# A change to a kernel

A Trainium2 kernel in Tile for eight cores. Each change is traced through the code before it is run; then its result is given, and at the end why.

## The inputs

From the reference program:

~~~python
kernel_name = 'mk_flamingo_gated_d1_seqx_r8_376c1c'
~~~

The reference program's inputs, by name, type and shape, before any split over the cores:

~~~text
x: bfloat16 [4, 256, 256]
ctx_512: bfloat16 [4, 256, 64]
g_xattn: bfloat16 [1]
g_ffn: bfloat16 [1]
L0_xattn_Wq: bfloat16 [2048, 256]
L0_xattn_w_kc_q: bfloat16 [16, 128, 192]
L0_xattn_w_kc_kv: bfloat16 [16, 128, 64]
L0_xattn_W_qr: bfloat16 [16, 192, 64]
L0_xattn_W_kr: bfloat16 [16, 64, 64]
L0_xattn_Wo: bfloat16 [256, 2048]
L0_ffn_in_gamma: bfloat16 [256]
L0_ffn_in_beta: bfloat16 [256]
L0_ffn_agg_w: bfloat16 [256, 256]
L0_ffn_agg_b: bfloat16 [256]
L0_ffn_pn_gamma: bfloat16 [256]
L0_ffn_pn_beta: bfloat16 [256]
L0_ffn_d1_w: bfloat16 [256, 1024]
L0_ffn_d1_b: bfloat16 [1024]
L0_ffn_d2_w: bfloat16 [1024, 256]
L0_ffn_d2_b: bfloat16 [256]
L0_ffn_bc_w: bfloat16 [256, 256]
L0_ffn_bc_b: bfloat16 [256]
L0_ffn_gate_w: bfloat16 [256, 256]
L0_ffn_gate_b: bfloat16 [256]
L0_ffn_out_gamma: bfloat16 [256]
L0_ffn_out_beta: bfloat16 [256]
~~~

## The kernel

This version passes the check below.

~~~python
import numpy as np
import ml_dtypes
from concourse import mybir
import concourse.bass as bass
BF = mybir.dt.bfloat16
F32 = mybir.dt.float32
AF = mybir.ActivationFunctionType
AX = mybir.AxisListType
ALU = mybir.AluOpType
GRP = [list(range(8))]
def input_shard_spec():
    c8 = ("core_a", "core_b", "hbm")
    return {
        "x": (("core_a", "core_b"), "hbm", None),
        "L0_xattn_Wq": (c8, None),
        "L0_xattn_w_kc_q": (c8, None, None),
        "L0_xattn_w_kc_kv": (c8, None, None),
        "L0_xattn_W_qr": (c8, None, None),
        "L0_xattn_W_kr": (c8, None, None),
        "L0_xattn_Wo": (None, c8),
    }
def _consts():
    inv = 1.0 / 10000.0 ** (np.arange(0, 64, 2, dtype=np.float32) / np.float32(64))
    fr = np.arange(256, dtype=np.float32)[:, None] * inv[None, :].astype(np.float32)
    sin = np.repeat(np.sin(fr), 2, axis=-1)
    cos = np.repeat(np.cos(fr), 2, axis=-1)
    sin[:, :32] *= -1.0
    big = np.concatenate([cos.reshape(128, 128), sin.reshape(128, 128)], axis=1)
    return np.ascontiguousarray(big.astype(ml_dtypes.bfloat16))
def kernel(tc, ins, outs):
    nc = tc.nc
    V, S, P, T, Y = nc.vector, nc.scalar, nc.gpsimd, nc.tensor, nc.sync
    out = outs[0]
    ctab = nc.inline_tensor(_consts(), name="ctab")
    def nosync(later, earlier):
        tc.add_manual_dep(later.ins, earlier.ins.name,
                          mybir.DependencyInfo(mybir.DependencyClass.NoSync, mybir.DependencyReason.DATA),
                          reason="order")
    with tc.sbuf_pool(name="sb", bufs=1) as sb, tc.psum_pool(name="pw", bufs=3) as pw, \
            tc.psum_pool(name="pe", bufs=3) as pe, tc.psum_pool(name="px", bufs=2) as px:
        def t_(shape, dt, name):
            return sb.tile(shape, dt, name=name)
        xo = t_([128, 256], BF, "xo")
        cst = t_([128, 256], BF, "cst")
        idt = t_([128, 128], BF, "idt")
        wq = t_([128, 2, 256], BF, "wq")
        kcq = t_([128, 2, 192], BF, "kcq")
        wqr = t_([96, 2, 2, 64], BF, "wqr")
        wkr = t_([64, 2, 64], BF, "wkr")
        kv = t_([128, 8, 64], BF, "kv")
        wo = t_([128, 2, 256], BF, "wo")
        kckv = t_([128, 2, 64], BF, "kckv")
        vecs = t_([128, 256], BF, "vecs")
        gb = t_([128, 2], BF, "gb")
        aggw = t_([128, 2, 256], BF, "aggw")
        gatew = t_([128, 2, 256], BF, "gatew")
        bcw = t_([128, 2, 256], BF, "bcw")
        d1 = t_([128, 2, 1024], BF, "d1")
        d2 = t_([128, 8, 256], BF, "d2")
        w2 = lambda n: ins["L0_ffn_" + n].rearrange("(c p) f -> p c f", p=128)
        ident = idt[:]
        cos = cst[:, 0:128].rearrange("p (c d) -> p c d", c=2)
        sin = cst[:, 128:256].rearrange("p (c d) -> p c d", c=2)
        mhalf = t_([128, 2], F32, "mhalf")
        eps0 = t_([128, 1], F32, "eps0")
        id8 = t_([128, 128], BF, "id8")
        onesb = t_([128, 128], BF, "onesb")
        kTd = t_([128, 1024], BF, "kTd")
        kvd = t_([128, 8, 66], BF, "kvd")
        wqrT = t_([128, 2, 96], BF, "wqrT")
        wkrT = t_([128, 2, 64], BF, "wkrT")
        qlz = t_([128, 4, 32], BF, "qlz")
        tt = t_([128, 2, 3], BF, "tt")
        er = t_([128, 3, 3], BF, "er")
        k3 = t_([128, 3], BF, "k3")
        sg3 = t_([128, 2, 3], F32, "sg3")
        tg = t_([128, 2], F32, "tg")
        warm = t_([128, 4], F32, "warm")
        xlg = t_([128, 2], BF, "xlg")
        xag = t_([128, 256], BF, "xag")
        xlall = t_([128, 8, 2], BF, "xlall")
        xall = t_([128, 8, 256], BF, "xall")
        vall = t_([128, 8, 256], BF, "vall")
        plall = t_([128, 8, 2], F32, "plall")
        cxall = t_([128, 8, 128], BF, "cxall")
        fall = t_([128, 8, 256], BF, "fall")
        def rstd_of(var_ap, eps, name):
            if eps:
                ve = t_([128, 1], F32, name + "_ve")
                V.tensor_scalar_add(ve[:], var_ap, eps)
                var_ap = ve[:]
            r = t_([128, 1], F32, name + "_r")
            P.tensor_tensor(r[:], var_ap, mhalf[:, 0:1], op=ALU.pow)
            return r
        ET = mybir.EngineType
        with tc.collective(replica_groups=GRP, sems=9,
                           shared_outs=[xlall[:], xall[:], vall[:], plall[:], cxall[:], fall[:]]) as cc:
          with tc.manual_schedule(engines={ET.PE, ET.Activation, ET.DVE, ET.Pool, ET.SP}):
            s_l, s_x, s_p, s_v, s_c, *s_f = cc.sems
            row = lambda n, a=1: ins[n].rearrange("(a b) -> a b", a=a)
            Y.dma_start(out=xo[:], in_=ins["x"][0])
            S.dma_start(out=wq[:], in_=ins["L0_xattn_Wq"].rearrange("(h k) d -> k h d", k=128))
            Y.dma_start(out=wqr[:].rearrange("p h c r -> p h (c r)"),
                        in_=ins["L0_xattn_W_qr"].rearrange("h (p c) r -> p h (c r)", c=2))
            S.dma_start(out=kcq[:], in_=ins["L0_xattn_w_kc_q"].rearrange("h k q -> k h q"))
            Y.dma_start(out=wkr[:], in_=ins["L0_xattn_W_kr"].rearrange("h d r -> d h r"))
            Y.dma_start(out=cst[:], in_=ctab[:, :])
            Y.dma_start(out=wo[:], in_=ins["L0_xattn_Wo"].rearrange("(c p) k -> p c k", p=128))
            Y.dma_start(out=kckv[:], in_=ins["L0_xattn_w_kc_kv"].rearrange("h k d -> k h d"))
            Y.dma_start(out=gb[:, 0:1], in_=row("g_xattn").to_broadcast([128, 1]))
            Y.dma_start(out=gb[:, 1:2], in_=row("g_ffn").to_broadcast([128, 1]))
            V.memset(warm[:], 0.5)
            V.memset(eps0[:], 1e-5)
            V.memset(onesb[:], 1.0)
            P.memset(ident, 0.0)
            P.affine_select(out=ident, in_=ident, compare_op=ALU.not_equal, fill=1.0, base=0,
                            pattern=[[-1, 128]], channel_multiplier=1)
            P.dma_start(out=kv[:].rearrange("p (b c) d -> p b c d", c=2),
                        in_=ins["ctx_512"].rearrange("b (p c) d -> p b c d", c=2))
            V.memset(vecs[:], 0.0)
            V.memset(mhalf[:], -0.5)
            V.memset(kvd[:, :, 64:66], 1.0)
            V.memset(wkrT[:], 0.0)
            V.memset(qlz[:], 0.0)
            V.memset(tt[:], 1.0 / 256.0)
            V.memset(tt[:, :, 2:3], -1.0)
            V.memset(er[:], 0.0)
            P.memset(k3[:], 1.0 / 256.0)
            P.memset(k3[:, 2:3], -1.0 / 256.0)
            P.memset(sg3[:], 1.0 / 512.0)
            P.memset(sg3[:, :, 0:1], 1.0 / 256.0)
            P.memset(sg3[:, :, 2:3], -1.0 / 512.0)
            for i, e in enumerate((256e-11 / (1.0 + 1e-6), 256e-6, 1e-6)):
                hi = float(np.float32(e).astype(ml_dtypes.bfloat16))
                V.memset(er[0:1, i, 0:1], hi)
                V.memset(er[32:33, i, 0:1], e - hi)
            def busy(n, pool=pw, tag="w", cols=512):
                pd = pool.tile([128, cols], F32, name="pd", tag=tag)
                for _ in range(n):
                    T.matmul(pd[:], onesb[:], onesb[:].unsqueeze(1).to_broadcast([128, cols // 128, 128]), start=True, stop=True)
            vec_names = ["in_gamma", "in_beta", "agg_b", "pn_gamma", "pn_beta", "d2_b", "bc_b", "gate_b", "out_gamma", "out_beta"]
            def load_vec(eng, i):
                eng.dma_start(out=vecs[i:i + 1, :], in_=row("L0_ffn_" + vec_names[i]))
            for i in (0, 1, 2, 3, 4, 5):
                load_vec(Y, i)
            Y.dma_start(out=vecs[10:14, :], in_=row("L0_ffn_d1_b", 4))
            for i in (6, 7, 8, 9):
                load_vec(Y, i)
            Y.dma_start(out=gatew[:], in_=w2("gate_w"))
            Y.dma_start(out=bcw[:], in_=w2("bc_w"))
            busy(7)
            st = t_([128, 6], F32, "st")
            V.bn_stats(st[:], xo[:])
            mv = t_([128, 2], F32, "mv")
            V.bn_aggr(mv[:], st[:])
            sd0 = t_([128, 1], F32, "sd0")
            S.activation(sd0[:], mv[:, 1:2], AF.Sqrt, bias=eps0[:, 0:1])
            r0 = t_([128, 1], F32, "r0")
            V.reciprocal(r0[:], sd0[:])
            S.activation(warm[:, 0:1], warm[:, 3:4], AF.Tanh)
            pxl = pw.tile([128, 2], F32, name="pxl", tag="w")
            for c in range(2):
                T.matmul(pxl[:, c:c + 1], xo[:, c * 128:(c + 1) * 128], ident[:, 127:128], start=True, stop=True)
            pwr = px.tile([128, 2, 128], BF, name="pwr", tag="x")
            for c in range(2):
                for h in range(2):
                    T.transpose(pwr[h * 64:(h + 1) * 64, c, 0:96], wqr[:, h, c, :], ident[0:96, 0:96])
            x0 = t_([128, 256], BF, "x0")
            V.tensor_scalar(x0[:], xo[:], mv[:, 0:1], r0[:, 0:1], op0=ALU.subtract, op1=ALU.mult)
            pxt = px.tile([128, 2, 128], BF, name="pxt", tag="x")
            for c in range(2):
                T.transpose(pxt[:, c, :], x0[:, c * 128:(c + 1) * 128], ident)
            tcs = t_([128, 8, 64], BF, "tcs")
            tsn = t_([128, 8, 64], BF, "tsn")
            kv4 = kv[:].rearrange("p (b c) d -> p b c d", c=2)
            ts4 = tsn[:].rearrange("p (b c) d -> p b c d", c=2)
            bc4 = lambda a, lo, hi: a[:, :, lo:hi].unsqueeze(1).to_broadcast([128, 4, 2, hi - lo])
            V.tensor_copy(wqrT[:], pwr[:, :, 0:96])
            V.tensor_copy(xag[:], pxt[:].rearrange("p c f -> p (c f)"))
            n = cc.remote_dma_broadcast_einops(xall[:], xag[:], remote_sem=s_x, repeat="R p f -> S p R f")
            cc.wait_inc(s_x, n, acquire=[xall[:]])
            V.tensor_copy(xlg[:], pxl[:])
            n = cc.remote_dma_broadcast_einops(xlall[:], xlg[:], remote_sem=s_l, repeat="R p f -> S p R f")
            cc.wait_inc(s_l, n, acquire=[xlall[:]])
            P.tensor_scalar_mul(id8[:], ident, 0.125)
            P.dma_start(out=d1[:], in_=w2("d1_w"))
            P.dma_start(out=d2[:], in_=w2("d2_w"))
            P.dma_start(out=aggw[:], in_=w2("agg_w"))
            xv = xall[:].rearrange("p r (c f) -> p r c f", c=2)
            pa = [pw.tile([96, 2, 256], F32, name=f"pa{qc}", tag="w") for qc in range(2)]
            a1 = t_([96, 2, 2, 256], BF, "a1")
            def A1(qc):
                for h in range(2):
                    T.matmul(pa[qc][:, h, :], kcq[:, h, qc:192:2], wq[:, h, :], start=True, stop=True)
                S.copy(a1[:, qc], pa[qc][:])
            pkr = pe.tile([128, 64], BF, name="pkr", tag="e")
            T.transpose(pkr[:], wkr[:].rearrange("d h r -> d (h r)"), ident[0:64, 0:64])
            A1(0)
            A1(1)
            for h in range(2):
                V.tensor_copy(wkrT[h * 64:(h + 1) * 64, h, :], pkr[h * 64:(h + 1) * 64, :])
            V.tensor_mul(ts4[:, :, :, 0:32], kv4[:, :, :, 32:64], bc4(sin, 0, 32))
            V.tensor_mul(ts4[:, :, :, 32:64], kv4[:, :, :, 0:32], bc4(sin, 32, 64))
            pw2 = px.tile([96, 2, 128], F32, name="pw2", tag="x")
            for qc in range(2):
                T.matmul(pw2[:, qc, :], wqrT[:, qc, :], wkrT[:].rearrange("p h d -> p (h d)"), start=True, stop=True)
            V.tensor_mul(tcs[:].rearrange("p (b c) d -> p b c d", c=2), kv4, bc4(cos, 0, 64))
            w2s = t_([96, 2, 128], BF, "w2s")
            V.tensor_copy(w2s[:], pw2[:])
            for i in range(2):
                V.tensor_add(kvd[:, i * 4:(i + 1) * 4, 0:64], tcs[:, i * 4:(i + 1) * 4], tsn[:, i * 4:(i + 1) * 4])
            pwt = pe.tile([128, 2, 2, 128], BF, name="pwt", tag="e")
            for h in range(2):
                for oc in range(2):
                    T.transpose(pwt[:, h, oc, :], wo[:, oc, h * 128:(h + 1) * 128], ident)
            woT = t_([128, 2, 256], BF, "woT")
            S.copy(woT[:], pwt[:].rearrange("p h o f -> p h (o f)"))
            pq = px.tile([128, 2, 128], F32, name="pq", tag="x")
            for c in range(2):
                for h in range(2):
                    for qc in range(2):
                        T.matmul(pq[:, c, h * 64:(h + 1) * 64], a1[:, qc, h, c * 128:(c + 1) * 128],
                                 w2s[:, qc, h * 64:(h + 1) * 64], start=(qc == 0), stop=(qc == 1))
            qf = t_([128, 2, 128], BF, "qf")
            S.copy(qf[:], pq[:])
            S.activation(tg[:], gb[:], AF.Tanh)
            pkt = [pe.tile([128, 512], BF, name=f"pkt{i}", tag="e") for i in range(2)]
            pv = pe.tile([128, 256], F32, name="pv", tag="e")
            for i in range(8):
                if i == 4:
                    for h in range(2):
                        T.matmul(pv[h * 64:(h + 1) * 64, :], kckv[:, h, :], woT[:, h, :], start=True, stop=True)
                for g in range(2):
                    T.transpose(pkt[i // 4][g * 64:(g + 1) * 64, i % 4 * 128:(i % 4 + 1) * 128], kvd[:, i, 0:64], ident)
            vf = t_([128, 256], BF, "vf")
            S.activation(vf[:], pv[:], AF.Copy, scale=tg[:, 0:1])
            V.tensor_copy(kTd[:, 0:512], pkt[0][:])
            V.tensor_copy(kTd[:, 512:1024], pkt[1][:])
            qT = t_([128, 1024], BF, "qT")
            def Q(b, pool, tag, hold=False):
                pqt = pool.tile([128, 2, 128], F32, name="pqt", tag=tag)
                for c in range(2):
                    T.matmul(pqt[:], qf[:, c, :], xv[:, 2 * b:2 * b + 2, c, :], start=(c == 0), stop=(c == 1))
                evac = lambda: S.copy(qT[:, b * 256:(b + 1) * 256], pqt[:].rearrange("p a b -> p (a b)"))
                return evac if hold else evac()
            E = t_([128, 8, 2, 256], BF, "E")
            nm = t_([128, 4, 2, 2], BF, "nm")
            psc, pst = {}, {}
            def phase(ms=(), xs=()):
                for b, h in ms:
                    psc[b, h] = pw.tile([128, 2, 256], F32, name=f"psc{h}", tag="w")
                for b, h in xs:
                    pool, tag = (pw, "w") if (b, h) == (3, 1) else (pe, "e")
                    pst[b, h] = pool.tile([128, 2, 256], F32, name=f"pst{h}", tag=tag)
                for u in range(2):
                    for b, h in ms:
                        hd = slice(h * 64, (h + 1) * 64)
                        T.matmul(psc[b, h][:, u, :], qT[hd, (2 * b + u) * 128:(2 * b + u + 1) * 128],
                                 kTd[hd, b * 256:(b + 1) * 256], start=True, stop=True)
                    for b, h in xs:
                        hd = slice(h * 64, (h + 1) * 64)
                        T.matmul(pst[b, h][:, u, :], kTd[hd, b * 256 + u * 128:b * 256 + (u + 1) * 128],
                                 qT[hd, b * 256:(b + 1) * 256], start=(u == 0), stop=False)
            def Mv(b, h):
                V.tensor_reduce(nm[:, b, h, :], psc[b, h][:], axis=AX.X, op=ALU.max, negate=True)
            def Xe(b, h):
                for u in range(2):
                    T.matmul(pst[b, h][:, :, u * 128:(u + 1) * 128], nm[:, b, h, u:u + 1].to_broadcast([128, 128]),
                             ident.unsqueeze(1).to_broadcast([128, 2, 128]), start=False, stop=(u == 1))
                S.activation(E[:, 2 * b + h], pst[b, h][:], AF.Exp)
            cxn = t_([128, 8, 128], BF, "cxn")
            ctx = {}
            def N1p(b, pool=pw, tag="w"):
                pcx = pool.tile([128, 2, 2, 65], F32, name="pcx", tag=tag)
                for u in range(2):
                    for h in range(2):
                        for k in range(2):
                            T.matmul(pcx[:, u, h, :], E[:, 2 * b + h, k, u * 128:(u + 1) * 128], kvd[:, 2 * b + k, 0:65],
                                     start=(k == 0), stop=(k == 1))
                ctx[b] = pcx
            rb = [t_([128, 2, 2, 1], F32, f"rb{b}") for b in range(4)]
            def N1r(b):
                V.reciprocal(rb[b][:], ctx[b][:, :, :, 64:65])
            def N1m(b):
                cn = t_([128, 2, 2, 64], BF, f"cn{b}")
                V.tensor_mul(cn[:], ctx[b][:, :, :, 0:64], rb[b][:].to_broadcast([128, 2, 2, 64]))
                ctx[b] = cn
            def N1a(b):
                cn = t_([128, 2, 2, 64], BF, f"cn{b}")
                for u in range(2):
                    for h in range(2):
                        S.activation(cn[:, u, h, :], ctx[b][:, u, h, 0:64], AF.Copy, scale=rb[b][:, u, h, :])
                ctx[b] = cn
            def N2(b):
                pct = pe.tile([128, 2, 128], BF, name="pct", tag="e")
                for u in range(2):
                    T.transpose(pct[:, u, :], ctx[b][:, u].rearrange("p h d -> p (h d)"), ident)
                ctx[b] = pct
            def N3(b, eng=V):
                (S.copy if eng is S else V.tensor_copy)(cxn[:, 2 * b:2 * b + 2, :], ctx[b][:])
            pl_ = px.tile([128, 4], F32, name="pql", tag="x")
            for c in range(2):
                T.matmul(pl_[:], qf[:, c, :], xv[:, 1:8:2, c, 127], start=(c == 0), stop=(c == 1))
            V.tensor_copy(qlz[0:64, :, 0:1], pl_[0:64, :].unsqueeze(2))
            V.tensor_copy(qlz[64:128, :, 1:2], pl_[64:128, :].unsqueeze(2))
            Q(0, pw, "w")
            Q(1, pw, "w")
            Q2 = Q(2, px, "x", True)
            psl = px.tile([128, 256], F32, name="psl", tag="x")
            for b in range(4):
                T.matmul(psl[b * 32:(b + 1) * 32, :], qlz[:, b, :], kTd[:, b * 256:(b + 1) * 256], start=True, stop=True)
            phase(ms=((0, 0), (0, 1)))
            phase(ms=((1, 1),), xs=((0, 0),))
            phase(xs=((0, 1),))
            Q2()
            nml = t_([128, 1], F32, "nml")
            V.tensor_reduce(nml[:], psl[:], axis=AX.X, op=ALU.max, negate=True)
            el = t_([128, 256], BF, "el")
            S.activation(el[:], psl[:], AF.Exp, bias=nml[:, 0:1])
            Mv(0, 0)
            pet = px.tile([128, 2, 128], BF, name="pet", tag="x")
            for k in range(2):
                T.transpose(pet[:, k, :], el[:, k * 128:(k + 1) * 128], ident)
            elT = t_([128, 2, 2, 4], BF, "elT")
            S.copy(elT[:].rearrange("p k h b -> p k b h"),
                   pet[:].rearrange("p k (b j) -> p k b j", j=32)[:, :, :, 0:2])
            Xe(0, 0)
            Mv(0, 1)
            Mv(1, 1)
            Q3 = Q(3, px, "x", True)
            Q3()
            pcl = px.tile([128, 12], F32, name="pcl", tag="x")
            for k in range(2):
                T.matmul(pcl[:, 4:12], onesb[:], elT[:, k].rearrange("p h b -> p (h b)"), start=(k == 0), stop=(k == 1))
            for h in range(2):
                for b in range(4):
                    for k in range(2):
                        T.matmul(pcl[h * 64:(h + 1) * 64, b:b + 1], kvd[:, 2 * b + k, 0:64], elT[:, k, h, b:b + 1],
                                 start=(k == 0), stop=(k == 1))
            rl = t_([128, 4], F32, "rl")
            for h in range(2):
                V.reciprocal(rl[h * 64:(h + 1) * 64, :], pcl[h * 64:(h + 1) * 64, 4 + 4 * h:8 + 4 * h])
            cl = t_([128, 4], BF, "cl")
            V.tensor_mul(cl[:], pcl[:, 0:4], rl[:])
            phase(ms=((1, 0),), xs=((1, 1),))
            phase(ms=((2, 1),), xs=((1, 0),))
            Mv(1, 0)
            Mv(2, 1)
            ppl = px.tile([128, 2, 4], F32, name="ppl", tag="x")
            for c in range(2):
                T.matmul(ppl[:, c, :], id8[:], xlall[:, 1:8:2, c], start=True, stop=False)
                T.matmul(ppl[:, c, :], vf[:, c * 128:(c + 1) * 128], cl[:], start=False, stop=True)
            pls = t_([128, 8, 2], F32, "pls")
            S.copy(pls[:].rearrange("p (b u) c -> p b u c", u=2),
                   ppl[:].rearrange("p c b -> p b c").unsqueeze(2).to_broadcast([128, 4, 2, 2]))
            n = cc.remote_dma_broadcast_einops(plall[:], pls[:], remote_sem=s_p, rearrange="R p S f -> S p R f")
            cc.wait_inc(s_p, n, acquire=[plall[:]])
            n = cc.remote_dma_broadcast_einops(vall[:], vf[:], remote_sem=s_v, repeat="R p f -> S p R f")
            cc.wait_inc(s_v, n, acquire=[vall[:]])
            Xe(0, 1)
            Xe(1, 1)
            phase(ms=((2, 0),))
            pvc = px.tile([128, 2, 128], BF, name="pvc", tag="x")
            for c in range(2):
                T.transpose(pvc[:, c, :], vecs[:, c * 128:(c + 1) * 128], ident)
            vcb = t_([128, 2, 16], BF, "vcb")
            vcf = t_([128, 2, 16], F32, "vcf")
            vgb = t_([128, 2, 2, 2], BF, "vgb")
            S.copy(vcb[:], pvc[:, :, 0:16])
            S.copy(vcf[:], vcb[:])
            S.activation(vgb[:, :, 0, :], vcb[:, :, 0:2], AF.Copy, scale=16.0)
            S.activation(vgb[:, :, 1, :], vcb[:, :, 3:5], AF.Copy, scale=16.0)
            Mv(2, 0)
            Xe(1, 0)
            phase(ms=((3, 1),), xs=((2, 1),))
            phase(ms=((3, 0),), xs=((2, 0),))
            Xe(2, 1)
            def ln_sums(which=1):
                ps = px.tile([128, 3], F32, name="pss", tag="x")
                T.matmul(ps[:], onesb[:], er[:, which, :], start=True, stop=False)
                for c in range(2):
                    T.matmul(ps[:], tt[:, c, 0:1].to_broadcast([128, 128]), tt[:, c, :], start=False, stop=(c == 1))
                return ps
            def ln_v(ps, name):
                v = t_([128, 1], F32, name + "v")
                V.tensor_scalar(v[:], ps[:, 1:2], ps[:, 2:3], ps[:, 0:1], op0=ALU.mult, op1=ALU.add)
                return v
            def ln_rstd(ps, name):
                return rstd_of(ln_v(ps, name)[:], 0.0, name)
            th = [t_([128, 2], F32, f"th{k}") for k in range(4)]
            tcg = [t_([128, 2], BF, f"tcg{k}") for k in range(4)]
            step = {}
            def K_in(k):
                V.tensor_mul(tcg[k][:], th[k][:], vgb[:, :, 1, 0])
            def K_stats(k, ps):
                r = ln_rstd(ps, f"k{k}")
                thb = t_([128, 2], F32, f"thb{k}")
                V.tensor_add(thb[:], th[k][:], vcf[:, :, 5])
                step[k] = [r[:, 0:1], thb, ps]
            def K_up(k):
                pu = px.tile([128, 8], F32, name="pu", tag="x")
                for j in range(8):
                    for c in range(2):
                        T.matmul(pu[:, j:j + 1], d1[:, c, j * 128:(j + 1) * 128], tcg[k][:, c:c + 1], start=(c == 0), stop=(c == 1))
                step[k].append(pu)
            def K_mid(k):
                ps, pu = step[k][2:4]
                uc = t_([128, 8], F32, f"uc{k}")
                V.scalar_tensor_tensor(uc[:], ncg[:], ps[:, 1:2], pu[:], op0=ALU.mult, op1=ALU.add)
                step[k].append(uc)
            def K_act(k):
                hh = t_([128, 8], F32, f"hh{k}")
                V.scalar_tensor_tensor(hh[:], step[k][4][:], step[k][0], c0[:], op0=ALU.mult, op1=ALU.add)
                step[k].append(hh)
            def K_gelu(k):
                gg = t_([128, 8], BF, f"gg{k}")
                S.activation(gg[:], step[k][5][:], AF.Gelu)
                step[k].append(gg)
            def K_down(k, between=lambda: None):
                thb, gg = step[k][1], step[k][6]
                pdl = px.tile([128, 2], F32, name="pdl", tag="x")
                for c in range(2):
                    for j in range(8):
                        T.matmul(pdl[:, c:c + 1], d2[:, j, c * 128:(c + 1) * 128], gg[:, j:j + 1], start=(j == 0), stop=(j == 7))
                V.tensor_add(tt[:, :, 0], pdl[:], thb[:])
                if k < 3:
                    V.tensor_add(th[k + 1][:], pdl[:], thb[:])
                    between()
                    if k < 2:
                        K_in(k + 1)
            lnf = float(1.0 / np.sqrt(1.0 + 1e-6))
            yl = t_([128, 2], F32, "yl")
            with nc.allow_low_precision("matmul operand"):
                V.tensor_reduce(tt[:, :, 0], plall[:].rearrange("p r c -> p c r"), axis=AX.X, op=ALU.add)
            V.tensor_reduce(yl[:], plall[:].rearrange("p r c -> p c r"), axis=AX.X, op=ALU.add)
            Mv(3, 1)
            ps = ln_sums(0)
            sv = ln_v(ps, "s")
            yg = t_([128, 2], BF, "yg")
            V.scalar_tensor_tensor(yg[:], yl[:], lnf, vgb[:, :, 0, 0], op0=ALU.mult, op1=ALU.mult)
            Mv(3, 0)
            Xe(2, 0)
            phase(xs=((3, 1), (3, 0)))
            Xe(3, 1)
            pt = px.tile([128, 2, 3], F32, name="pt", tag="x")
            for i in range(2):
                for c in range(2):
                    T.matmul(pt[:, i, 0:2], aggw[:, c, i * 128:(i + 1) * 128], vgb[:, c, 0, :], start=(c == 0), stop=(c == 1))
                for c in range(2):
                    T.matmul(pt[:, i, 2:3], aggw[:, c, i * 128:(i + 1) * 128], yg[:, c:c + 1], start=(c == 0), stop=(c == 1))
            Xe(3, 0)
            N1p(0)
            pc0 = pe.tile([128, 8, 2], F32, name="pc0", tag="e")
            for j in range(8):
                for c in range(2):
                    T.matmul(pc0[:, j, :], d1[:, c, j * 128:(j + 1) * 128], vgb[:, c, 1, :], start=(c == 0), stop=(c == 1))
            sr = rstd_of(sv[:], 0.0, "s")
            nga = t_([128, 2], F32, "nga")
            V.tensor_scalar_mul(nga[:], pt[:, :, 0], -lnf)
            ca = t_([128, 2], F32, "ca")
            V.scalar_tensor_tensor(ca[:], pt[:, :, 1], 1.0 / 16.0, vcf[:, :, 2], op0=ALU.mult, op1=ALU.add)
            yc = t_([128, 2], F32, "yc")
            V.scalar_tensor_tensor(yc[:], nga[:], ps[:, 1:2], pt[:, :, 2], op0=ALU.mult, op1=ALU.add)
            S.activation(warm[:, 1:2], warm[:, 3:4], AF.Gelu)
            V.scalar_tensor_tensor(tt[:, :, 0], yc[:], sr[:, 0:1], ca[:], op0=ALU.mult, op1=ALU.add)
            V.scalar_tensor_tensor(th[0][:], yc[:], sr[:, 0:1], ca[:], op0=ALU.mult, op1=ALU.add)
            N1r(0)
            K_in(0)
            ps = ln_sums()
            K_stats(0, ps)
            N1p(1)
            K_up(0)
            ncg = t_([128, 8], F32, "ncg")
            V.tensor_scalar_mul(ncg[:], pc0[:, :, 0], -1.0)
            c0 = t_([128, 8], F32, "c0")
            V.scalar_tensor_tensor(c0[:].rearrange("p (q c) -> p q c", c=2), pc0[:, :, 1].rearrange("p (q c) -> p q c", c=2),
                                   1.0 / 16.0, vcf[:, :, 10:14].rearrange("p c q -> p q c"), op0=ALU.mult, op1=ALU.add)
            N1p(2)
            N1p(3, pe, "e")
            N1m(0)
            K_mid(0)
            K_act(0)
            N1r(1)
            N1r(2)
            N1r(3)
            N1m(1)
            N1m(3)
            N2(0)
            busy(1, pe, "e")
            K_gelu(0)
            N3(0, S)
            N1a(2)
            K_down(0, lambda: (N2(1), N3(1)))
            N2(3)
            ps = ln_sums()
            K_stats(1, ps)
            N2(2)
            K_up(1)
            N3(3, S)
            N3(2, S)
            n = cc.remote_dma_broadcast_einops(cxall[:], cxn[:], remote_sem=s_c, rearrange="R p S f -> S p R f")
            cc.wait_inc(s_c, n, acquire=[cxall[:]])
            K_mid(1)
            K_act(1)
            K_gelu(1)
            pog = pw.tile([128, 2, 256], F32, name="pog", tag="w")
            for i in range(2):
                T.matmul(pog[:, i, :], ident[:, 8 + i:9 + i].to_broadcast([128, 128]), vecs[:], start=True, stop=True)
            po = [pw.tile([128, 128], F32, name=f"po{c}", tag="w") for c in range(2)]
            for c in range(2):
                T.matmul(po[c][:], ident, xo[:, c * 128:(c + 1) * 128], start=True, stop=False)
            pg = pe.tile([128, 2, 128], F32, name="pg", tag="e")
            for i in range(2):
                T.matmul(pg[:, i, :], vecs[:, i * 128:(i + 1) * 128], ident[:, 7:8].to_broadcast([128, 128]), start=(i == 0), stop=False)
            busy(2, pe, "e")
            K_down(1)
            busy(1, pe, "e", 256)
            og = t_([128, 2, 256], F32, "og")
            S.activation(og[:], pog[:], AF.Copy, scale=tg[:, 1:2])
            def O(c, lo, hi):
                for r in range(lo, hi):
                    T.matmul(po[c][:], cxall[:, r, :], vall[:, r, c * 128:(c + 1) * 128], start=False, stop=(r == 7))
            O(0, 0, 2)
            ps = ln_sums()
            K_stats(2, ps)
            O(0, 2, 6)
            K_up(2)
            O(0, 6, 8)
            O(1, 0, 8)
            busy(1, pe, "e")
            K_mid(2)
            sty = t_([128, 2, 6], F32, "sty")
            K_act(2)
            V.bn_stats(sty[:, 0, :], po[0][:])
            K_gelu(2)
            V.bn_stats(sty[:, 1, :], po[1][:])
            mvy = t_([128, 2], F32, "mvy")
            V.bn_aggr(mvy[:], sty[:])
            r1 = rstd_of(mvy[:, 1:2], 1e-5, "ln1")
            K_down(2)
            K_in(3)
            xc = t_([128, 256], BF, "xc")
            for c in range(2):
                S.activation(xc[:, c * 128:(c + 1) * 128], po[c][:], AF.Identity, scale=-1.0, bias=mvy[:, 0:1])
            busy(1, pe, "e")
            busy(1, pe, "e", 256)
            ps = ln_sums()
            K_stats(3, ps)
            busy(1, pe, "e", 256)
            K_up(3)
            dr = t_([128, 128], BF, "dr")
            V.tensor_scalar(dr[:], ident, r1[:, 0:1], -1.0, op0=ALU.mult, op1=ALU.mult)
            px1 = pe.tile([128, 2, 128], F32, name="px1", tag="e")
            for c in range(2):
                T.matmul(px1[:, c, :], xc[:, c * 128:(c + 1) * 128], dr[:], start=True, stop=True)
            K_mid(3)
            x1T = t_([128, 2, 128], BF, "x1T")
            S.copy(x1T[:], px1[:])
            K_act(3)
            K_gelu(3)
            for i in range(2):
                for c in range(2):
                    T.matmul(pg[:, i, :], gatew[:, c, i * 128:(i + 1) * 128], x1T[:, c, :], start=False, stop=(i + c == 2))
            tgt = t_([128, 2, 128], BF, "tgt")
            S.activation(tgt[:], pg[:], AF.Tanh, scale=0.5)
            x1s = t_([128, 2, 128], BF, "x1s")
            V.tensor_mul(x1s[:], x1T[:], x1T[:])
            yb = t_([128, 256], F32, "yb")
            for c in range(2):
                V.tensor_add(yb[:, c * 128:(c + 1) * 128], og[:, 1, c * 128:(c + 1) * 128], po[c][:])
            K_down(3)
            gs = t_([128, 2, 128], BF, "gs")
            S.activation(gs[:], tgt[:], AF.Square, bias=1.0)
            g1 = t_([128, 2, 128], BF, "g1")
            V.tensor_scalar_add(g1[:], tgt[:], 1.0)
            gx = t_([128, 2, 128], BF, "gx")
            V.tensor_mul(gx[:], g1[:], x1T[:])
            pz = pw.tile([128, 2, 128], F32, name="pz", tag="w")
            T.matmul(pz[:].rearrange("p c f -> p (c f)"), dr[:], xc[:], start=True, stop=False)
            psz = px.tile([128, 3], F32, name="psz", tag="x")
            T.matmul(psz[:], onesb[:], er[:, 2, :], start=True, stop=False)
            for c in range(2):
                T.matmul(psz[:, 0:1], x1s[:, c, :], k3[:, 0:1], start=False, stop=False)
                T.matmul(psz[:, 1:3], x1T[:, c, :], k3[:, 1:3], start=False, stop=False)
            pb = pe.tile([128, 2], F32, name="pb", tag="e")
            pb2 = pw.tile([128, 2], F32, name="pb2", tag="w")
            for p in (pb, pb2):
                for i in range(2):
                    T.matmul(p[:, i:i + 1], vecs[:, i * 128:(i + 1) * 128], ident[:, 6:7], start=(i == 0), stop=False)
            for p in (pb, pb2):
                for i in range(2):
                    for c in range(2):
                        T.matmul(p[:, i:i + 1], bcw[:, c, i * 128:(i + 1) * 128], tt[:, c, 0:1], start=False, stop=(i + c == 2))
            b3 = t_([128, 2, 3], BF, "b3")
            V.tensor_mul(b3[:], sg3[:], pb[:].unsqueeze(2).to_broadcast([128, 2, 3]))
            bs = t_([128, 2], BF, "bs")
            S.activation(bs[:], pb2[:], AF.Square, scale=1.0 / 32.0)
            db = [t_([128, 128], BF, f"db{i}") for i in range(2)]
            for c in range(2):
                V.tensor_scalar(db[c][:], ident, pb[:, c:c + 1], 0.5, op0=ALU.mult, op1=ALU.mult)
            for c in range(2):
                T.matmul(psz[:, 1:3], g1[:, c, :], b3[:, c, 1:3], start=False, stop=False)
                T.matmul(psz[:, 0:1], gx[:, c, :], b3[:, c, 0:1], start=False, stop=False)
            for c in range(2):
                T.matmul(psz[:, 0:1], gs[:, c, :], bs[:, c:c + 1], start=False, stop=(c == 1))
            for c in range(2):
                T.matmul(pz[:, c, :], g1[:, c, :], db[c][:], start=False, stop=(c == 1))
            vz = t_([128, 1], F32, "vz")
            V.tensor_scalar(vz[:], psz[:, 1:2], psz[:, 2:3], psz[:, 0:1], op0=ALU.mult, op1=ALU.add)
            r2 = rstd_of(vz[:], 0.0, "ln2")
            pzf = pz[:].rearrange("p c f -> p (c f)")
            z = t_([128, 256], F32, "z")
            V.scalar_tensor_tensor(z[:], pzf, psz[:, 1:2], og[:, 0, :], op0=ALU.subtract, op1=ALU.mult)
            fin = t_([128, 256], BF, "fin")
            V.scalar_tensor_tensor(fin[:], z[:], r2[:, 0:1], yb[:], op0=ALU.mult, op1=ALU.add)
            cuts = (0, 32, 64, 96, 128)
            rows = [slice(a, b) for a, b in zip(cuts, cuts[1:])]
            for i in range(4):
                n = cc.remote_dma_broadcast_einops(fall[rows[i]], fin[rows[i]], remote_sem=s_f[i], repeat="R p f -> S p R f")
                cc.wait_inc(s_f[i], n, acquire=[fall[rows[i]]])
          ov = out.rearrange("b (u p) f -> p (b u) f", p=128)
          for arm in tc.SwitchCoreId([ET.SP, ET.Activation], n=128):
              if arm.logical % 8 == 0:
                  Y.dma_start(out=ov[:, 0, :], in_=fin[:])
                  for i in range(4):
                      (S, Y)[i % 2].dma_start(out=ov[rows[i], 1:8, :], in_=fall[rows[i], 1:8, :])
~~~

## The check

Each version is built for the chip and then run in the instruction-level simulator with its race detector on. The run must end, and the outputs must be finite and agree with the reference within bounds. A version can fail by a data race, a semaphore race, a deadlock, NaN or inf, wrong values, a read of memory that it has not written, or a refusal by the build. The simulator fills memory that was never written with NaN and refuses most reads of bytes that still belong to an earlier tile. Tile gives a tile its slot at its first write; tiles of one tag take their slots in the order in which the code first writes them, while other ready work may be reordered; a deadlock over slots is found when the kernel is built.

## Change 1, to the kernel above

~~~diff
--- before.py
+++ after.py
@@ -36,8 +36,19 @@
         tc.add_manual_dep(later.ins, earlier.ins.name,
                           mybir.DependencyInfo(mybir.DependencyClass.NoSync, mybir.DependencyReason.DATA),
                           reason="order")
-    with tc.sbuf_pool(name="sb", bufs=1) as sb, tc.psum_pool(name="pw", bufs=3) as pw, \
-            tc.psum_pool(name="pe", bufs=3) as pe, tc.psum_pool(name="px", bufs=2) as px:
+    class Banks:
+        def __init__(self, pool, tags):
+            self.pool, self.tags, self.i = pool, tags, 0
+        def order(self, *tags):
+            self.tags, self.i = tags, 0
+        def tile(self, shape, dt, name, tag):
+            if tag not in BANKS:
+                tag = self.tags[self.i % len(self.tags)]
+                self.i += 1
+            return self.pool.tile(shape, dt, name=name, tag=tag)
+    BANKS = ("w0", "w1", "w2", "e0", "e1", "e2", "x0", "x1")
+    with tc.sbuf_pool(name="sb", bufs=1) as sb, tc.psum_pool(name="ps", bufs=1) as psum:
+        pw, pe, px = Banks(psum, BANKS[0:3]), Banks(psum, BANKS[3:6]), Banks(psum, BANKS[6:8])
         def t_(shape, dt, name):
             return sb.tile(shape, dt, name=name)
         xo = t_([128, 256], BF, "xo")
@@ -246,12 +257,9 @@
             E = t_([128, 8, 2, 256], BF, "E")
             nm = t_([128, 4, 2, 2], BF, "nm")
             psc, pst = {}, {}
-            def phase(ms=(), xs=()):
-                for b, h in ms:
-                    psc[b, h] = pw.tile([128, 2, 256], F32, name=f"psc{h}", tag="w")
-                for b, h in xs:
-                    pool, tag = (pw, "w") if (b, h) == (3, 1) else (pe, "e")
-                    pst[b, h] = pool.tile([128, 2, 256], F32, name=f"pst{h}", tag=tag)
+            def phase(ms=(), xs=(), banks=()):
+                for i, (b, h) in enumerate(ms + xs):
+                    (psc if i < len(ms) else pst)[b, h] = pw.tile([128, 2, 256], F32, name=f"s{b}{h}", tag=banks[i])
                 for u in range(2):
                     for b, h in ms:
                         hd = slice(h * 64, (h + 1) * 64)
@@ -263,10 +271,11 @@
                                  qT[hd, b * 256:(b + 1) * 256], start=(u == 0), stop=False)
             def Mv(b, h):
                 V.tensor_reduce(nm[:, b, h, :], psc[b, h][:], axis=AX.X, op=ALU.max, negate=True)
-            def Xe(b, h):
+            def Xe(b, h, then=lambda: None):
                 for u in range(2):
                     T.matmul(pst[b, h][:, :, u * 128:(u + 1) * 128], nm[:, b, h, u:u + 1].to_broadcast([128, 128]),
                              ident.unsqueeze(1).to_broadcast([128, 2, 128]), start=False, stop=(u == 1))
+                then()
                 S.activation(E[:, 2 * b + h], pst[b, h][:], AF.Exp)
             cxn = t_([128, 8, 128], BF, "cxn")
             ctx = {}
@@ -303,33 +312,36 @@
                 T.matmul(pl_[:], qf[:, c, :], xv[:, 1:8:2, c, 127], start=(c == 0), stop=(c == 1))
             V.tensor_copy(qlz[0:64, :, 0:1], pl_[0:64, :].unsqueeze(2))
             V.tensor_copy(qlz[64:128, :, 1:2], pl_[64:128, :].unsqueeze(2))
-            Q(0, pw, "w")
-            Q(1, pw, "w")
-            Q2 = Q(2, px, "x", True)
-            psl = px.tile([128, 256], F32, name="psl", tag="x")
+            Q(0, pw, "w0")
+            Q(1, pw, "w1")
+            Q2 = Q(2, px, "x1", True)
+            psl = px.tile([128, 256], F32, name="psl", tag="x0")
             for b in range(4):
                 T.matmul(psl[b * 32:(b + 1) * 32, :], qlz[:, b, :], kTd[:, b * 256:(b + 1) * 256], start=True, stop=True)
-            phase(ms=((0, 0), (0, 1)))
-            phase(ms=((1, 1),), xs=((0, 0),))
-            phase(xs=((0, 1),))
+            phase(((0, 0), (0, 1)), (), ("w2", "w0"))
+            phase(((1, 1),), ((0, 0),), ("w1", "e0"))
             Q2()
+            Q3 = Q(3, pe, "e1", True)
+            phase(((1, 0),), ((0, 1),), ("x1", "e2"))
             nml = t_([128, 1], F32, "nml")
             V.tensor_reduce(nml[:], psl[:], axis=AX.X, op=ALU.max, negate=True)
             el = t_([128, 256], BF, "el")
             S.activation(el[:], psl[:], AF.Exp, bias=nml[:, 0:1])
+            Q3()
             Mv(0, 0)
-            pet = px.tile([128, 2, 128], BF, name="pet", tag="x")
+            Mv(0, 1)
+            Mv(1, 1)
+            Mv(1, 0)
+            pet = px.tile([128, 2, 128], BF, name="pet", tag="x0")
             for k in range(2):
                 T.transpose(pet[:, k, :], el[:, k * 128:(k + 1) * 128], ident)
             elT = t_([128, 2, 2, 4], BF, "elT")
             S.copy(elT[:].rearrange("p k h b -> p k b h"),
                    pet[:].rearrange("p k (b j) -> p k b j", j=32)[:, :, :, 0:2])
             Xe(0, 0)
-            Mv(0, 1)
-            Mv(1, 1)
-            Q3 = Q(3, px, "x", True)
-            Q3()
-            pcl = px.tile([128, 12], F32, name="pcl", tag="x")
+            phase(((2, 1),), ((1, 0),), ("w2", "e1"))
+            Xe(0, 1)
+            pcl = px.tile([128, 12], F32, name="pcl", tag="x0")
             for k in range(2):
                 T.matmul(pcl[:, 4:12], onesb[:], elT[:, k].rearrange("p h b -> p (h b)"), start=(k == 0), stop=(k == 1))
             for h in range(2):
@@ -342,14 +354,10 @@
                 V.reciprocal(rl[h * 64:(h + 1) * 64, :], pcl[h * 64:(h + 1) * 64, 4 + 4 * h:8 + 4 * h])
             cl = t_([128, 4], BF, "cl")
             V.tensor_mul(cl[:], pcl[:, 0:4], rl[:])
-            phase(ms=((1, 0),), xs=((1, 1),))
-            phase(ms=((2, 1),), xs=((1, 0),))
-            Mv(1, 0)
-            Mv(2, 1)
-            ppl = px.tile([128, 2, 4], F32, name="ppl", tag="x")
-            for c in range(2):
-                T.matmul(ppl[:, c, :], id8[:], xlall[:, 1:8:2, c], start=True, stop=False)
-                T.matmul(ppl[:, c, :], vf[:, c * 128:(c + 1) * 128], cl[:], start=False, stop=True)
+            phase(((2, 0),), ((1, 1),), ("w0", "e0"))
+            ppl = px.tile([128, 2, 4], F32, name="ppl", tag="x1")
+            Xe(1, 1, lambda: [T.matmul(ppl[:, c, :], id8[:], xlall[:, 1:8:2, c], start=(c == 0), stop=False) for c in range(2)]
+               + [T.matmul(ppl[:, c, :], vf[:, c * 128:(c + 1) * 128], cl[:], start=False, stop=(c == 1)) for c in range(2)])
             pls = t_([128, 8, 2], F32, "pls")
             S.copy(pls[:].rearrange("p (b u) c -> p b u c", u=2),
                    ppl[:].rearrange("p c b -> p b c").unsqueeze(2).to_broadcast([128, 4, 2, 2]))
@@ -357,24 +365,25 @@
             cc.wait_inc(s_p, n, acquire=[plall[:]])
             n = cc.remote_dma_broadcast_einops(vall[:], vf[:], remote_sem=s_v, repeat="R p f -> S p R f")
             cc.wait_inc(s_v, n, acquire=[vall[:]])
-            Xe(0, 1)
-            Xe(1, 1)
-            phase(ms=((2, 0),))
-            pvc = px.tile([128, 2, 128], BF, name="pvc", tag="x")
+            Mv(2, 0)
+            Xe(1, 0)
+            pvc = px.tile([128, 2, 128], BF, name="pvc", tag="x0")
             for c in range(2):
                 T.transpose(pvc[:, c, :], vecs[:, c * 128:(c + 1) * 128], ident)
             vcb = t_([128, 2, 16], BF, "vcb")
             vcf = t_([128, 2, 16], F32, "vcf")
             vgb = t_([128, 2, 2, 2], BF, "vgb")
             S.copy(vcb[:], pvc[:, :, 0:16])
-            S.copy(vcf[:], vcb[:])
-            S.activation(vgb[:, :, 0, :], vcb[:, :, 0:2], AF.Copy, scale=16.0)
-            S.activation(vgb[:, :, 1, :], vcb[:, :, 3:5], AF.Copy, scale=16.0)
-            Mv(2, 0)
-            Xe(1, 0)
-            phase(ms=((3, 1),), xs=((2, 1),))
-            phase(ms=((3, 0),), xs=((2, 0),))
+            P.tensor_scalar_mul(vgb[:, :, 0, :], vcb[:, :, 0:2], 16.0)
+            P.tensor_scalar_mul(vgb[:, :, 1, :], vcb[:, :, 3:5], 16.0)
+            P.tensor_copy(vcf[:], vcb[:])
+            phase(((3, 1),), ((2, 0),), ("w1", "e2"))
+            Mv(2, 1)
+            Xe(2, 0)
+            phase(((3, 0),), ((2, 1),), ("w0", "e0"))
+            Mv(3, 1)
             Xe(2, 1)
+            phase((), ((3, 1), (3, 0)), ("e1", "w2"))
             def ln_sums(which=1):
                 ps = px.tile([128, 3], F32, name="pss", tag="x")
                 T.matmul(ps[:], onesb[:], er[:, which, :], start=True, stop=False)
@@ -430,17 +439,15 @@
                         K_in(k + 1)
             lnf = float(1.0 / np.sqrt(1.0 + 1e-6))
             yl = t_([128, 2], F32, "yl")
+            V.tensor_reduce(yl[:], plall[:].rearrange("p r c -> p c r"), axis=AX.X, op=ALU.add)
             with nc.allow_low_precision("matmul operand"):
                 V.tensor_reduce(tt[:, :, 0], plall[:].rearrange("p r c -> p c r"), axis=AX.X, op=ALU.add)
-            V.tensor_reduce(yl[:], plall[:].rearrange("p r c -> p c r"), axis=AX.X, op=ALU.add)
-            Mv(3, 1)
-            ps = ln_sums(0)
-            sv = ln_v(ps, "s")
             yg = t_([128, 2], BF, "yg")
             V.scalar_tensor_tensor(yg[:], yl[:], lnf, vgb[:, :, 0, 0], op0=ALU.mult, op1=ALU.mult)
             Mv(3, 0)
-            Xe(2, 0)
-            phase(xs=((3, 1), (3, 0)))
+            px.order("x1", "x0")
+            ps = ln_sums(0)
+            sv = ln_v(ps, "s")
             Xe(3, 1)
             pt = px.tile([128, 2, 3], F32, name="pt", tag="x")
             for i in range(2):
@@ -449,6 +456,8 @@
                 for c in range(2):
                     T.matmul(pt[:, i, 2:3], aggw[:, c, i * 128:(i + 1) * 128], yg[:, c:c + 1], start=(c == 0), stop=(c == 1))
             Xe(3, 0)
+            pw.order("w1", "w0", "w2")
+            pe.order("e2", "e0", "e1")
             N1p(0)
             pc0 = pe.tile([128, 8, 2], F32, name="pc0", tag="e")
             for j in range(8):
@@ -509,7 +518,8 @@
             po = [pw.tile([128, 128], F32, name=f"po{c}", tag="w") for c in range(2)]
             for c in range(2):
                 T.matmul(po[c][:], ident, xo[:, c * 128:(c + 1) * 128], start=True, stop=False)
-            pg = pe.tile([128, 2, 128], F32, name="pg", tag="e")
+            pg = pe.tile([128, 2, 128], F32, name="pg", tag="e0")
+            pe.order("e1", "e2")
             for i in range(2):
                 T.matmul(pg[:, i, :], vecs[:, i * 128:(i + 1) * 128], ident[:, 7:8].to_broadcast([128, 128]), start=(i == 0), stop=False)
             busy(2, pe, "e")
~~~

### Trace

1. The diff, hunk by hunk.
- Pools: three PSUM pools (3+3+2 slots) become one pool `psum`, `bufs=1`, with eight tags `w0..w2`, `e0..e2`, `x0`, `x1`. `Banks.tile` rotates its tags unless an explicit tag is given; `order` resets the rotation.
- `phase` takes `banks`; `Xe` gains `then`.
- The score section: explicit banks, Q3 moved to `e1`, and new orders for `phase`, `Mv` and `Xe`.
- `ppl`: its four matmuls move inside `Xe(1, 1, ...)` with new start/stop flags.
- `vgb` and `vcf` move from ScalarE to GpSimd.
- `yl`, `tt`, `Mv(3, 0)` and `ln_sums(0)` are reordered; `px.order`, `pw.order` and `pe.order` are added.
- `pg` is pinned to `e0`, then `pe.order("e1", "e2")`.

2. Space and names. Eight tags with one slot each make 8 banks. The largest tile is `[128, 2, 256]` F32, 2 × 256 × 4 = 2048 bytes, exactly one bank; PSUM has 8 banks of 2 KiB per partition. `BANKS` is assigned before the three `Banks(...)` calls, and `busy` takes its default `pool=pw` after that. `ms + xs` receives only tuples at every call, and `banks` has as many entries as tiles each time.

3. Early rotation. `w`: pd w0, pxl w1, pa0 w2, pa1 w0. `x`: pwr x0, pxt x1, pw2 x0, pq x1, pl_ x0. `e`: pkr e0, pwt e1, pkt0 e2, pkt1 e0, pv e1. Does any new tenant precede the code of its predecessor's last reader? pa1 follows pd, which has no reader. pw2 follows pwr, read by the `wqrT` copy; pq follows pxt, read by the `xag` copy. pkt1 follows pkr, read by the two `wkrT` copies. pv follows pwt, read by the `woT` copy. pl_ follows pw2, read by `w2s`. All those readers stand earlier.

4. Explicit banks, first half. With one slot per tag, a writer that precedes its predecessor's reader in program order could deadlock, so each is checked.
- Q0 w0 after pa1 (`a1` copy issued); Q1 w1 after pxl (`xlg`); Q2 x1 after pq (`qf`); psl x0 after pl_ (two `qlz` copies).
- Phase 1: psc00 w2 after pa0; psc01 w0 after Q0, evacuated at once.
- Phase 2: psc11 w1 after Q1; pst00 e0 after pkt1, copied to `kTd`.
- `Q2()` issues the ScalarE copy of x1. Q3 takes e1 after pv, read by `vf`. Then psc10 takes x1 and pst01 takes e2 after pkt0. Both readers are already issued.
- `nml` and `el` read psl; pet then takes x0.
Nothing here waits on a later line.

5. Second half of the scores.
- All four first maxima are issued before pet: w2, w0, w1, x1 become free.
- `Xe(0, 0)` empties e0. `phase(((2, 1),), ((1, 0),), ("w2", "e1"))`: w2 freed by Mv(0,0), e1 by `Q3()`.
- `Xe(0, 1)` empties e2. pcl x0 follows pet, read by the `elT` copy.
- psc20 w0 after Mv(0,1); pst11 e0 after Exp(0,0). ppl x1 after Mv(1,0).
- pvc x0 follows pcl, read by `rl` and `cl`.
- psc31 w1 after Mv(1,1); pst20 e2 after Exp(0,1). psc30 w0 after `Mv(2, 0)`; pst21 e0 after Exp(1,1).
- pst31 e1 after Exp(1,0); pst30 w2 after `Mv(2, 1)`.
Every predecessor reader is printed earlier, so slots raise no cycle.

6. Are the data ready in this new order? Scores with b=2 need qT columns 512..767, from `Q2()` before phase 3; b=3 needs `Q3()`, issued before the maxima. Each `Xe(b, h)` needs `nm`: Mv(2,0) precedes Xe(2,0), Mv(2,1) precedes Xe(2,1), Mv(3,1) and Mv(3,0) precede their two uses. All eight (b, h) pairs appear once in ms, xs, Mv and Xe. E is complete before `N1p(0)`.

7. ppl's flags. The order is id8 c=0 `start=True`, id8 c=1 `start=False`, vf c=0, vf c=1. Does c=1 add to stale data from psc10 in x1? The Trainium skill's "PSUM — Partial Sum Buffer" says a first_mm matmul clears the written-bits over the whole bank in the quadrants it writes, and a later matmul without it overwrites where the bit is clear. The c=0 output covers all 128 partitions, so every quadrant is cleared; columns 4..7 are overwritten by id8, and both vf matmuls then add. The Xe matmuls preceding it write e0, another bank. The sum is as before. `cl` is issued on VectorE earlier, and `pls` reads after all four.

8. GpSimd ops. Could these touch PSUM? `vcb`, `vgb` and `vcf` are SBUF tiles; only `S.copy(vcb[:], pvc[:, :, 0:16])` reads PSUM, on ScalarE. The scale by 16.0 gives the same bf16 values, and `vcf` is a widening copy. Their readers (`yg`, pt, pc0, `ca` among them) come later, with dependencies tracked by Tile. If GpSimd's queue sits behind the receives of `plall` and `vall`, those depend on `pls` and `vf` of every core, neither of which needs vgb. That chain ends.

9. The x rotation after `px.order("x1", "x0")`. ps(0) x1 follows ppl (`pls` issued); pt x0 follows pvc. The next ps is x1: `sv` and `yc` read the old one and both precede it. pu x0 follows pt, read by `nga`, `ca`, `yc`. Each round then takes three tiles: pdl(k) replaces ps(k), last read in K_mid(k); ps(k+1) replaces pu(k), same reader; pu(k+1) replaces pdl(k), read by the tt and th adds. For k=3, pdl replaces ps(3), and psz replaces pu(3). All read in time.

10. The w and e rotations.
- w: pcx0 w1 after Mv(3,1); pcx1 w0 after Mv(3,0); pcx2 w2 after Exp(3,0); pog w1 after N1m(0); po0 w0 after N1m(1); po1 w2 after N1a(2); pz w1 after `og`; pb2 w0 after `yb`, the last reader of po0.
- e: pc0 e2 after Exp(2,0); pcx3 e0 after Exp(2,1); pct0 e1 after Exp(3,1); busy e2 after `ncg` and `c0`; pct1 e0 after N1m(3); pct3 e1 after N3(0, S); pct2 e2 after busy.
- pg e0 after N3(1). Then busy alternates: e1 (pct3 read by N3(3, S)), e2 (pct2 read by N3(2, S)), e1, e2, e1, e2; px1 takes e1 and pb e2. Does a busy matmul ever strike pg's open group? The rotation now omits e0, so no.

11. Order of `yl` and `tt`: both read `plall` and neither overwrites the other's input. `ln_sums(0)` on TensorE follows the VectorE write of tt; `Mv(3, 0)` needs only psc30, written earlier. No loop between the two queues.

12. Weighing. No fault was met. The riskiest new access is id8's c=1 matmul into ppl without a start, closed by `start=(c == 0)` clearing the whole bank first. Next is the single slot per tag, closed tenant by tenant in steps 3 to 5 and 9 to 10. The forecast is a pass.

Verdict before the run: it passes the check (chance of passing: 90 in 100).

### Result

The version passed the check.

## Why change 1 passed

A near version deadlocked:

~~~text
concourse.bass_interp.DeadlockException: Deadlock detected!
Tile pd_771 (needed by I-772, InstMatmult from kernel.py::151) is waiting for a slot of tag 'e0' of pool 'ps' (bufs=1); all of that tag's slots are held by pg_698.
If the tiles on a line above must be live at the same time, raise bufs= for their tag or give some of them another tag.
Core 0, ins I-789, InstMatmult from kernel.py::433 deadlocked waiting for instruction I-772, InstMatmult from kernel.py::151 to start in instruction I-789
Core 0, ins I-790, InstMatmult from kernel.py::433 deadlocked waiting for instruction I-789, InstMatmult from kernel.py::433 to start in instruction I-790
[cut]
~~~

From that version to this one:

~~~diff
--- before.py
+++ after.py
@@ -519,5 +519,6 @@
             for c in range(2):
                 T.matmul(po[c][:], ident, xo[:, c * 128:(c + 1) * 128], start=True, stop=False)
-            pg = pe.tile([128, 2, 128], F32, name="pg", tag="e")
+            pg = pe.tile([128, 2, 128], F32, name="pg", tag="e0")
+            pe.order("e1", "e2")
             for i in range(2):
                 T.matmul(pg[:, i, :], vecs[:, i * 128:(i + 1) * 128], ident[:, 7:8].to_broadcast([128, 128]), start=(i == 0), stop=False)
~~~

The place most easily broken is `pg`'s long life. It is first written by the `vecs` matmuls, yet its last reader is `S.activation(tgt[:], pg[:], AF.Tanh, scale=0.5)`, after gate matmuls that stand later on TensorE than several `busy` fillers.

`Banks.tile` chooses blindly by `self.i % len(self.tags)`, and each tag has `bufs=1`. After `pe.order("e2", "e0", "e1")` the near version takes: `pc0` e2, `pcx` e0, four tiles e1, e2, e0, e1 (`pct`, `pd`, `pct`, `pct`), `pct` e2, `pg` e0, `busy(2, ...)` e1, `busy(1, pe, "e", 256)` e2, then the `busy` after `O(1, 0, 8)` e0 again. That is `pd_771`, the next tile of e0 after `pg`; the message says it waits for e0, "held by pg_698". The release needs gate matmuls queued behind that filler, so the build finds a cycle and no program results.

Naming `tag="e0"` changes no bank; `pe.order("e1", "e2")` is what removes e0. The fillers then take e1, e2, e1, e2, e1, e2, `px1` e1 and `pb` e2. The original `pe` with `bufs=3` left two slots of tag "e" free while `pg` held one. The rule, a tag whose slots are all held stalls its next tile, comes from the message.

The trace in hindsight. The forecast was right. Step 10 decided it: it pinned `pg` to e0 and counted e1, e2 for the six fillers, then `px1` and `pb`, which recounts correctly. Its question was whether a filler would "strike pg's open group"; the near version's fault is a slot wait on that same reuse, closed by the same omission of e0.

Step 8's "If GpSimd's queue sits behind the receives" was a guess: here `cc.wait_inc` without `block_collective=True` declares a count and itself holds no engine, so those receives do not hold Pool. Step 12 ranked `ppl`'s missing start first and did not name `pg`. The pass shows the slot order builds; `ppl`'s flags gave right values in the simulator, and on a chip are not run.

To carry over. When a pool's shared slots become single-slot tags handed out in rotation, run the rotation past every tile that stays open across later allocations, and check that it never returns to that tag before the last reader.
